# A change to a kernel

A Trainium2 kernel in raw Bass for eight cores. Each change is traced through the code before it is run; then its result is given, and at the end why.

## The inputs

From the reference program:

~~~python
kernel_name = 'mk_prb_d1_jaxref_1024_4d715f'
def setup_inputs(seed: int = 0):
    np.random.seed(seed)
    _w = jnp.asarray
    def _L0_attn_setup():
        import jax, jax.numpy as jnp
        import numpy as np
        NUM_HEADS = 16
        EPS = 1e-05
        key = jax.random.key(seed)
        ks = jax.random.split(key, 9)
        B, S, D = (2, 2048, 1024)
        s = 1.0 / np.sqrt(D)
        return {'x': jax.random.normal(ks[0], (B, S, D), dtype=jnp.float32), 'Wq': jax.random.uniform(ks[1], (D, D), jnp.float32, -s, s), 'bq': jax.random.uniform(ks[2], (D,), jnp.float32, -s, s), 'Wk': jax.random.uniform(ks[3], (D, D), jnp.float32, -s, s), 'bk': jax.random.uniform(ks[4], (D,), jnp.float32, -s, s), 'Wv': jax.random.uniform(ks[5], (D, D), jnp.float32, -s, s), 'bv': jax.random.uniform(ks[6], (D,), jnp.float32, -s, s), 'Wo': jax.random.uniform(ks[7], (D, D), jnp.float32, -s, s), 'bo': jax.random.uniform(ks[8], (D,), jnp.float32, -s, s)}
    _L0_attn_in = _L0_attn_setup()
    def _L0_ffn_setup():
        import jax, jax.numpy as jnp
        import numpy as np
        LN_EPS = 1e-12
        key = jax.random.key(seed)
        ks = jax.random.split(key, 8)
        B, S, H, I, E = (4, 2048, 1024, 4096, 8)
        sH = 1.0 / np.sqrt(H)
        sI = 1.0 / np.sqrt(I)
        return {'hidden_states': jax.random.normal(ks[0], (B, S, H), dtype=jnp.float32), 'Wr': jax.random.uniform(ks[1], (E, H), jnp.float32, -sH, sH), 'W1': jax.random.uniform(ks[2], (E, H, I), jnp.float32, -sH, sH), 'b1': jax.random.uniform(ks[3], (E, I), jnp.float32, -sH, sH), 'Wo': jax.random.uniform(ks[4], (I, H), jnp.float32, -sI, sI), 'bo': jax.random.uniform(ks[5], (H,), jnp.float32, -sI, sI), 'gamma': jnp.ones((H,), jnp.float32), 'beta': jnp.zeros((H,), jnp.float32)}
    _L0_ffn_in = _L0_ffn_setup()
    _d = {
        "L0_attn_x": _L0_attn_in["x"],
        "L0_attn_Wq": _L0_attn_in["Wq"],
        "L0_attn_bq": _L0_attn_in["bq"],
        "L0_attn_Wk": _L0_attn_in["Wk"],
        "L0_attn_bk": _L0_attn_in["bk"],
        "L0_attn_Wv": _L0_attn_in["Wv"],
        "L0_attn_bv": _L0_attn_in["bv"],
        "L0_attn_Wo": _L0_attn_in["Wo"],
        "L0_attn_bo": _L0_attn_in["bo"],
        "L0_ffn_Wr": _L0_ffn_in["Wr"],
        "L0_ffn_W1": _L0_ffn_in["W1"],
        "L0_ffn_b1": _L0_ffn_in["b1"],
        "L0_ffn_Wo": _L0_ffn_in["Wo"],
        "L0_ffn_bo": _L0_ffn_in["bo"],
        "L0_ffn_gamma": _L0_ffn_in["gamma"],
        "L0_ffn_beta": _L0_ffn_in["beta"],
    }
    _x0 = _d["L0_attn_x"]
    _d["L0_attn_x"] = jax.random.normal(jax.random.fold_in(jax.random.key(seed), 1), (4, 4096, 1024), dtype=_x0.dtype)
    del _x0
    return _d
~~~

## The kernel

This version passes the check below. Parts that the changes do not touch are left out, as marked.

~~~python
import numpy as np
import ml_dtypes
from contextlib import ExitStack
import concourse.bass as bass
import concourse.mybir as mybir
from concourse.bass_utils import run_bass_kernel_spmd
F32 = mybir.dt.float32
BF16 = mybir.dt.bfloat16
I32 = mybir.dt.int32
AF = mybir.ActivationFunctionType
ALU = mybir.AluOpType
AX = mybir.AxisListType.X
BF = ml_dtypes.bfloat16
D = 1024
S = 4096
T = 2048
NE = 8
NP = 8
CAP = 288
NSLOT = NE * CAP
NBLK = NSLOT // 128
NPASS = 8
XR = 864
HR = 768
EPS1 = 1e-5
EPS3 = 1e-12
def groups_first():
    out = []
    for k in range(4):
        out.append([("Q", k), ("K", k), ("K", 4 + k), ("V", k), ("NQ", k), ("NK", k),
                    ("V", 4 + k), ("NK", 4 + k)])
# ... lines 32 to 40 stand in the diff
def n_units(kind):
    return 8 if kind in ("Q", "K", "V") else 1
def base_of(g):
    return 32 * g + (1 if g >= 2 else 0)
# ... lines 45 to 62 stand in the diff
    x_h = nc.dram_tensor("xseq", [S, D], F32, kind="ExternalInput").ap()
    wq_h = nc.dram_tensor("wq_c", [NP, 128, 1024], F32, kind="ExternalInput").ap()
    wk_h = nc.dram_tensor("wk_c", [NP, 128, 1024], F32, kind="ExternalInput").ap()
    wv_h = nc.dram_tensor("wv_c", [NP, 128, 1024], F32, kind="ExternalInput").ap()
# ... lines 67 to 70 left out
    bo_h = nc.dram_tensor("bo_b", [128, D], F32, kind="ExternalInput").ap()
    bo2_h = nc.dram_tensor("bo2_b", [128, D], F32, kind="ExternalInput").ap()
    ga_h = nc.dram_tensor("ga_b", [128, D], F32, kind="ExternalInput").ap()
    be_h = nc.dram_tensor("be_b", [128, D], F32, kind="ExternalInput").ap()
    y_h = nc.dram_tensor("y", [T, D], F32, kind="ExternalOutput").ap()
    xn_scr = nc.dram_tensor("xn_scr", [T, D], BF16, kind="Internal").ap()
    xb_scr = nc.dram_tensor("xb_scr", [T, D], F32, kind="Internal").ap()
    res_scr = nc.dram_tensor("res_scr", [T, D], F32, kind="Internal").ap()
# ... lines 79 to 91 left out
    cb[:, 256:384] = np.triu(np.ones((128, 128)))
# ... lines 93 to 95 left out
    ctx = ExitStack()
    with ctx:
        E = ctx.enter_context
        def sb(stack, name, cols, dt):
            return stack.enter_context(nc.sbuf_tensor(name, [128, cols], dt))
        constf = sb(ctx, "constf", 144, F32)
        constb = sb(ctx, "constb", 384, BF16)
        small = sb(ctx, "small", 344, F32)
        idf, w8, ecol = constf[:, 0:128], constf[:, 128:136], constf[:, 136:144]
        idb, bones, up = constb[:, 0:128], constb[:, 128:256], constb[:, 256:384]
        wrt, b1s = small[:, 0:64], small[:, 64:320]
        bqs, bks, bvs = small[:, 320:328], small[:, 328:336], small[:, 336:344]
        epsA = sb(ctx, "epsA", 1, F32)
        epsC = sb(ctx, "epsC", 1, F32)
        bn = [sb(ctx, f"bn{j}", 12, F32) for j in range(2)]
        mv = [sb(ctx, f"mv{j}", 2, F32) for j in range(2)]
        sd = [sb(ctx, f"sd{j}", 1, F32) for j in range(2)]
        rs = [sb(ctx, f"rs{j}", 1, F32) for j in range(2)]
        nmr = [sb(ctx, f"nmr{j}", 1, F32) for j in range(2)]
        nta = sb(ctx, "nta", 1, F32)
        ntb = sb(ctx, "ntb", 1, F32)
        mx = sb(ctx, "mx", 12, F32)
        mq = sb(ctx, "mq", 1, F32)
        mk = sb(ctx, "mk", 1, F32)
        msw = sb(ctx, "msw", 1, F32)
        msi = sb(ctx, "msi", 1, I32)
        negm = [sb(ctx, f"negm{j}", 1, F32) for j in range(2)]
        desti = sb(ctx, "desti", 16, I32)
        tokid = sb(ctx, "tokid", 16, I32)
# ... lines 125 to 131 stand in the diff
        wo2 = sb(ctx, "wo2", 32 * 1024, BF16)
        st_a = ExitStack()
        O_u = sb(st_a, "O_u", 16 * 1024, BF16)
        wo = sb(st_a, "wo", 8 * 1024, BF16)
        st_a.close()
        st_a = ExitStack()
        xtf = [sb(st_a, f"xtf{j}", D, F32) for j in range(2)]
# ... lines 139 to 141 left out
        xe = [sb(st_a, f"xe{j}", D, BF16) for j in range(4)]
        xb = [sb(st_a, f"xb{j}", D, F32) for j in range(2)]
        rb = [sb(st_a, f"rb{j}", D, F32) for j in range(2)]
        gas = sb(st_a, "gas", D, F32)
        bes = sb(st_a, "bes", D, F32)
# ... lines 147 to 151 left out
        sums = sb(st_w, "sums", 512, F32)
        rec = sb(st_w, "rec", 512, F32)
        ones = sb(st_w, "ones", 128, BF16)
# ... lines 155 to 158 left out
        oh = sb(st_w, "oh", 128, BF16)
# ... lines 160 to 169 left out
        w1r = [sb(ctx, f"w1r{j}", 2048, BF16) for j in range(4)]
        st_b = ExitStack()
        KT = [None, None]
        QT = [None, None]
        V = [None, None]
        KT[0] = sb(st_b, "KT0", S, BF16)
        QT[0] = sb(st_b, "QT0", T, BF16)
        V[0] = sb(st_b, "V0", 32 * 192, BF16)
        wqkv = [sb(st_b, f"wqkv{j}", 3072, BF16) for j in range(2)]
        sqq = sb(st_b, "sqq", 2048, BF16)
        st_c = ExitStack()
# ... lines 181 to 187 stand in the diff
        xnb = [sb(st_c, f"xnb{j}", D, BF16) for j in range(2)]
        xt = [sb(st_c, f"xt{j}", D, F32) for j in range(4)]
# ... lines 190 to 199 stand in the diff
        def ps(stack, name, cols, dt):
            return stack.enter_context(nc.psum_tensor(name, [128, cols], dt))
        pa = ExitStack()
        sc = [ps(pa, f"sc{j}", 1024, F32) for j in range(2)]
        acc = [ps(pa, f"acc{j}", 512, F32) for j in range(2)]
        fb = [ps(pa, f"fb{j}", 512, F32) for j in range(2)]
# ... lines 206 to 216 left out
        def sem(name):
            return E(nc.semaphore(name))
        s_cst = sem("s_cst")
        s_bos = sem("s_bos")
# ... lines 221 to 234 left out
        s_F = sem("s_F")
        s_E = sem("s_E")
        s_E0 = sem("s_E0")
        s_sqr = sem("s_sqr")
# ... lines 239 to 245 stand in the diff
        s_d = sem("s_d")
        s_lg = sem("s_lg")
        s_oh = sem("s_oh")
        s_dst = sem("s_dst")
# ... lines 250 to 256 left out
        s_ob = sem("s_ob")
# ... lines 258 to 262 left out
        s_rs = [sem(f"s_rs{j}") for j in range(2)]
        s_gb = sem("s_gb")
# ... lines 265 to 288 left out
        idx = [index_of(g) for g in range(NP)]
        plans = [fill_plan(g) for g in range(NP - 1)]
        n_groups = base_of(NP)
        pos_last = {g: max(idx[g].values()) for g in range(NP)}
        out_ve, out_se, n_ve, n_se = {}, {}, 0, 0
        for g in range(NP):
            for key, f in sorted(idx[g].items(), key=lambda kv: kv[1]):
                if g == 0 and key[0] in ("Q", "K"):
                    n_se += 1
                    out_se[f] = n_se
                else:
                    n_ve += 1
                    out_ve[f] = n_ve
        done_at = []
# ... lines 303 to 311 stand in the diff
            if g == 0:
                return 3 * (i % 4) + (1 if kind == "NQ" else 2 if i < 4 else 3)
            return 12 + 3 * (g - 1) + (1 if kind == "NQ" else 2 if i < 4 else 3)
        def square_slot(g, key):
            kind, i = key
            if g == 0:
                return 0 if kind == "NQ" else 1 if i < 4 else 2
            return i % 4
        def blocks_of_step(e):
            lo = (CAP * (e - 1)) // 128 if e >= 1 else 0
            return list(range(lo, CAP * e // 128)) if e >= 1 else []
        def loads_of_step(e):
            if e + 1 >= NE:
                return []
            lo = -(-CAP * (e + 1) // 128)
            return list(range(lo, -(-CAP * (e + 2) // 128)))
        in_order = [("T", b) for b in range(3)]
        for e in range(NE + 1):
            outs = [(b, oc) for b in blocks_of_step(e) for oc in range(32)]
            for ic in range(32):
                if ic % 8 == 4 and ic // 8 >= 1 and ic // 8 - 1 < len(loads_of_step(e)):
                    in_order.append(("T", loads_of_step(e)[ic // 8 - 1]))
# ... lines 334 to 336 left out
        def sp_ffn_lists(sy, p):
            lo = p * NSLOT
            with nc.allow_non_contiguous_dma(reason="slot lists"):
                sy.dma_start(out=idxg[:, :], in_=perm_g[bass.ds(lo, NSLOT), :].rearrange(
                    "(b p) o -> p (b o)", p=128)).then_inc(f_ix, 16)
                sy.dma_start(out=idxs[:, :], in_=perm_s[bass.ds(lo, NSLOT), :].rearrange(
                    "(b p) o -> p (b o)", p=128)).then_inc(f_ix, 16)
        def sp_ffn_weights(sy):
            for k in range(NE * 16):
                if k >= 4:
                    sy.wait_ge(f_Z, 2 * (k - 4) + 2)
                sy.dma_start(out=w1r[k % 4][:, :], in_=w1bf[k]).then_inc(f_w[k % 4], 16)
# ... lines 349 to 353 left out
        def _(sy):
            for i in range(32):
                row = (i // 2) * 128 + (T if i % 2 else 0)
                if i >= 4:
                    sy.wait_ge(s_nm, i - 3)
                sy.dma_start(out=xt[i % 4][:, :], in_=x_h[row:row + 128, :]).then_inc(s_xl[i % 4], 16)
            sy.wait_ge(s_dst, 1)
            n = sy.value_load(npi[0:1, 0:1])
# ... lines 362 to 367 stand in the diff
            sy.wait_ge(s_O, 32)
            for j in range(4):
                sy.wait_ge(s_w1c[j], 16 * 32)
            for k in range(4):
# ... lines 372 to 383 stand in the diff
            with sy.If(n > 1):
                with sy.Fori(1, n) as p:
                    meet(sy)
                    sp_ffn_lists(sy, p)
                    sp_ffn_weights(sy)
# ... lines 389 to 394 left out
        def gp_gather_rows(ge, b):
            if b >= 2:
                ge.wait_ge(f_sc[b % 2], 16 * (b // 2))
            ge.indirect_dma_start(
                out=xb[b % 2][:, :], out_offset=None, in_=xb_scr[:, :],
                in_offset=bass.IndirectOffsetOnAxis(idxg[:, b:b + 1], 0)).then_inc(f_xb[b % 2], 16)
            ge.indirect_dma_start(
                out=rb[b % 2][:, :], out_offset=None, in_=res_scr[:, :],
                in_offset=bass.IndirectOffsetOnAxis(idxg[:, b:b + 1], 0)).then_inc(f_rb[b % 2], 16)
            ge.indirect_dma_start(
                out=xg[b % 2][:, :], out_offset=None, in_=x_h[0:T, :],
# ... lines 406 to 412 stand in the diff
            ge.tensor_tensor(out=rb[b % 2][:, :], in0=rb[b % 2][:, :], in1=xg[b % 2][:, :],
                             op=ALU.add).then_inc(f_xa, 1)
            ge.wait_ge(f_xa, b + 1)
            ge.tensor_tensor(out=rb[b % 2][:, :], in0=rb[b % 2][:, :], in1=bes[:, :],
                             op=ALU.add).then_inc(f_be, 1)
        def gp_scatter(ge, b):
            ge.wait_ge(f_o, b + 1)
            ge.indirect_dma_start(
                out=y_h[:, :], out_offset=bass.IndirectOffsetOnAxis(idxs[:, b:b + 1], 0),
                in_=xb[b % 2][:, :], in_offset=None,
                bounds_check=T - 1, oob_is_err=False).then_inc(f_sc[b % 2], 16)
        def gp_ffn(ge, first):
            nxt = 4
            for b in range(NBLK):
                while nxt < NBLK and in_order.index(("T", nxt - 4)) < in_order.index(("Y", b)):
                    gp_gather_xe(ge, nxt)
                    nxt += 1
                    if nxt == 6:
# ... lines 431 to 438 stand in the diff
                    for j in range(2):
                        gp_beta(ge, j)
                    while nxt < NBLK and in_order.index(("T", nxt - 4)) < in_order.index(("Y", b)):
# ... lines 442 to 448 left out
        def _(ge):
            def load_w(g):
                ge.dma_start(out=wqkv[g % 2][:, 0:1024], in_=wq_h[g]).then_inc(s_w[g % 2], 16)
                ge.dma_start(out=wqkv[g % 2][:, 1024:2048], in_=wk_h[g]).then_inc(s_w[g % 2], 16)
                ge.dma_start(out=wqkv[g % 2][:, 2048:3072], in_=wv_h[g]).then_inc(s_w[g % 2], 16)
            load_w(0)
            ge.memset(V[0][:, :].rearrange("p (c s) -> p c s", s=192)[:, :, 64:128], 1.0).then_inc(s_ms, 1)
            ge.memset(fillg[:, :], 0).then_inc(s_ms, 1)
            ge.memset(fills[:, :], T).then_inc(s_ms, 1)
            ge.memset(ones[:, :], 1.0).then_inc(s_ms, 1)
# ... lines 459 to 468 left out
            ge.memset(V[1][:, :].rearrange("p (c s) -> p c s", s=192)[:, :, 64:128], 1.0).then_inc(s_ms, 1)
# ... lines 470 to 478 left out
            for g in range(NP):
                if g + 2 < NP:
                    ge.wait_ge(s_F, pos_last[g] + 1)
                    load_w(g + 2)
                for c in range(16):
                    if c % 4 == 0:
                        ge.wait_ge(s_P, 128 * g + 8 * c + 1)
# ... lines 486 to 530 left out
        def te_block_in(te, b):
# ... lines 532 to 534 left out
            for kc in range(8):
                ins = te.transpose(xp[b % 2][:, kc * 128:(kc + 1) * 128],
                                   xe[b % 4][:, kc * 128:(kc + 1) * 128], idb[:, :])
            ins.then_inc(f_T, 1)
        def te_hidden(te, e, ic):
# ... lines 540 to 547 left out
            lo = (e * CAP) % XR
            for kc in range(8):
                ins = te.matmul(zp[z % 2][:, 0:CAP],
                                w1r[k % 4][:, kc * 256 + (ic % 2) * 128:kc * 256 + (ic % 2 + 1) * 128],
                                xeT[:, kc * XR + lo:kc * XR + lo + CAP],
                                start=(kc == 0), stop=(kc == 7))
            ins.then_inc(f_Z, 1)
        def te_out(te, b, ic):
# ... lines 556 to 559 left out
            lo = ic * HR + (b * 128) % HR
            for hb in range(2):
                ins = te.matmul(yp[b % 2][:, hb * 512:(hb + 1) * 512], hT[:, lo:lo + 128],
                                wo2[:, ic * 1024 + hb * 512:ic * 1024 + (hb + 1) * 512],
                                start=(ic == 0), stop=(ic == 31))
            if ic == 31:
                ins.then_inc(f_Y, 1)
        def te_ffn(te):
# ... lines 568 to 581 left out
            for hb in range(2):
                for ic in range(32):
                    lo = ic * HR + (b * 128) % HR
                    ins = te.matmul(yp[b % 2][:, hb * 512:(hb + 1) * 512], hT[:, lo:lo + 128],
                                    wo2[:, ic * 1024 + hb * 512:ic * 1024 + (hb + 1) * 512],
                                    start=(ic == 0), stop=(ic == 31))
# ... lines 588 to 598 stand in the diff
                    else:
                        te.wait_ge(s_E0, out_se[f - 2])
                if kind in ("Q", "K"):
                    off = 0 if kind == "Q" else 1024
                    ins = te.matmul(bank[:, :], w[:, off + u * 128:off + (u + 1) * 128],
                                    xnT[:, u * S + i * 512:u * S + (i + 1) * 512],
                                    start=(u == 0), stop=(u == 7))
                elif kind == "V":
                    j = u // 2
                    for kc in range((u % 2) * 4, (u % 2) * 4 + 4):
                        tok = (4 * i + j) * 128
                        ins = te.matmul(bank[:, j * 128:(j + 1) * 128],
# ... lines 611 to 627 stand in the diff
                a = i - 1
                if 0 <= a < 32:
                    te.wait_ge(s_nm, a + 1)
                    t = a // 2
                    if a % 2 == 0:
                        if t >= 2:
                            te.wait_ge(s_xf, t - 1)
                        for kc in range(8):
                            ins = te.transpose(tp1[t % 2][:, kc * 128:(kc + 1) * 128],
                                               xnf[t % 2][:, kc * 128:(kc + 1) * 128], idf[:, :])
                    else:
                        if t >= 1:
                            te.wait_ge(s_xp, t)
                        for kc in range(8):
                            ins = te.transpose(pb[:, kc * 128:(kc + 1) * 128],
                                               xnb[t % 2][:, kc * 128:(kc + 1) * 128], idb[:, :])
                    ins.then_inc(s_tr, 1)
                r = i - 3
                if 0 <= r < 32 and r % 2 == 0:
                    t = r // 2
                    te.wait_ge(s_xf, t + 1)
                    for kc in range(8):
                        ins = te.matmul(lgp[:, t * 8:(t + 1) * 8],
                                        xtf[t % 2][:, kc * 128:(kc + 1) * 128],
                                        wrt[:, kc * 8:(kc + 1) * 8], start=(kc == 0), stop=(kc == 7))
                    ins.then_inc(s_rt, 1)
                if i >= 10:
                    k = (i - 10) // 8
                    if k < 3:
                        todo = first[k][(i - 10) % 8:(i - 10) % 8 + 1]
                        at_first = (i - 10) % 8 == 0
                    else:
                        todo = first[3] if i == 35 else []
                        at_first = i == 35
                    if at_first:
                        te.wait_ge(s_w[0], 48)
                        te.wait_ge(s_xo, 4 * k + 4)
# ... lines 665 to 671 stand in the diff
                    if f in out_ve:
                        te.wait_ge(s_E, out_ve[f])
                    else:
                        te.wait_ge(s_E0, out_se[f])
                    seen[0] = f
            def scores(n):
                g, r = divmod(n, 128)
                qt, c = divmod(r, 32)
                copied(idx[g][("Q", qt)])
                copied(idx[g][("K", c // 4)])
                if n >= 2:
                    te.wait_ge(s_P, n - 1)
                for h in range(2):
                    ins = te.matmul(sc[n % 2][:, h * 512:(h + 1) * 512],
                                    KT[g % 2][h * 64:(h + 1) * 64, c * 128:(c + 1) * 128],
# ... lines 687 to 728 stand in the diff
            for tt in range(16):
                te.wait_ge(s_O, 29 + tt // 4)
                if tt >= 2:
                    te.wait_ge(s_ob, tt - 1)
                else:
                    te.wait_ge(s_P, 1024)
                for g in range(8):
                    for hb in range(2):
                        ins = te.matmul(yp[tt % 2][:, hb * 512:(hb + 1) * 512],
# ... lines 738 to 740 left out
                ins.then_inc(s_op, 1)
# ... lines 742 to 745 left out
            te.wait_ge(s_ob, 16)
# ... lines 747 to 753 left out
        def se_block_in(se, b):
# ... lines 755 to 757 left out
            lo = (b * 128) % XR
            n = min(128, XR - lo)
            if n < 128:
                se.activation(out=view[:, :, 0:128 - n], in_=src[:, :, n:128], func=AF.Copy)
            se.activation(out=view[:, :, lo:lo + n], in_=src[:, :, 0:n], func=AF.Copy).then_inc(f_X, 1)
        def se_gelu(se, e, ic):
            z = e * 32 + ic
            se.wait_ge(f_Z, z + 1)
            lo = (e * CAP) % HR
            n = min(CAP, HR - lo)
# ... lines 768 to 771 left out
            se.activation(out=hT[:, ic * HR + lo:ic * HR + lo + n], in_=zp[z % 2][:, 0:n],
# ... lines 773 to 782 left out
                se.wait_ge(f_vs, k + 1)
                se.activation(out=sd[j][:, :], in_=mv[j][:, 1:2], func=AF.Sqrt,
                              bias=epsC[:, :]).then_inc(f_sq, 1)
        @block.scalar
# ... lines 787 to 793 stand in the diff
                kind, i = key
                if kind not in ("Q", "K"):
                    return
                f = idx[0][key]
                dst, bias = (QT[0], bqs[:, 0:1]) if kind == "Q" else (KT[0], bks[:, 0:1])
                slot = 0 if kind == "Q" else 1 if i < 4 else 2
                se.wait_ge(s_F, f + 1)
                if i % 4 >= 1:
                    se.wait_ge(s_F, idx[0][{0: ("NQ", i - 1), 1: ("NK", i - 1), 2: ("NK", i - 1)}[slot]] + 1)
                se.activation(out=sqq[:, slot * 512:(slot + 1) * 512], in_=fb[f % 2][:, :],
                              func=AF.Square, bias=bias).then_inc(s_sqr, 1)
                se.activation(out=dst[:, i * 512:(i + 1) * 512], in_=fb[f % 2][:, :],
                              func=AF.Identity, bias=bias).then_inc(s_E0, 1)
            for i in range(36):
# ... lines 808 to 837 left out
                if 11 <= i < 35:
                    project(first[(i - 11) // 8][(i - 11) % 8])
            for key in first[3]:
                project(key)
            se.wait_ge(s_nm, 32)
            for n in range(1024):
# ... lines 844 to 853 stand in the diff
                se.activation(out=rt[tt][:, :], in_=rt[tt][:, :], func=AF.Identity,
                              bias=nmr[tt % 2][:, :], scale=rs[tt % 2][:, :]).then_inc(s_oa, 1)
            for tt in range(16):
                se.wait_ge(s_ob, tt + 1)
                se.activation(out=rt[tt][:, :], in_=rt[tt][:, :], func=AF.Relu).then_inc(s_rl, 1)
# ... lines 859 to 861 left out
                se.activation(out=sd[tt % 2][:, :], in_=mv[tt % 2][:, 1:2], func=AF.Sqrt,
                              bias=epsA[:, :]).then_inc(s_osq, 1)
                if tt >= 13:
# ... lines 865 to 871 stand in the diff
                    meet(se)
                    for b in range(3):
                        se_block_in(se, b)
                    se_ffn(se)
        def ve_ffn(ve, link):
            for b in range(NBLK):
                j = b % 2
                last = b == NBLK - 1
# ... lines 880 to 882 left out
                for h in range(2):
                    lo = h * 512
                    if last or h == 0:
                        ve.wait_ge(f_Y, b + 1 + (h if last else 0))
                        hi = lo + 512 if last else 1024
                        ins = ve.tensor_tensor(out=xb[j][:, lo:hi], in0=yp[j][:, lo:hi],
                                               in1=xb[j][:, lo:hi], op=ALU.add)
                        ins.then_inc(f_Ye, 1)
                        ve.wait_ge(f_Ye, b + 1 + (h if last else 0))
                    link(ve.bn_stats(out=bn[j][:, h * 6:h * 6 + 6], in_=xb[j][:, lo:lo + 512]))
                ins = ve.bn_aggr(out=mv[j][:, :], in_=bn[j][:, :].rearrange("p (c s) -> p c s", s=6))
                if b >= NBLK - 3:
                    k = b - (NBLK - 3)
                    ins.then_inc(f_vs, 1)
                    ve.wait_ge(f_vs, k + 1)
                else:
                    link(ins)
# ... lines 900 to 903 left out
                    for _ in range(3):
# ... lines 905 to 909 left out
                link(ve.scalar_tensor_tensor(out=xb[j][:, :], in0=xb[j][:, :], scalar=mv[j][:, 0:1],
# ... lines 911 to 915 left out
                ve.scalar_tensor_tensor(out=xb[j][:, :], in0=xb[j][:, :], scalar=rs[j][:, :],
                                        in1=rb[j][:, :], op0=ALU.mult, op1=ALU.add).then_inc(f_o, 1)
        @block.vector
        def _(ve):
            chain = [0]
            def link(ins):
                ins.then_inc(s_d, 1)
                chain[0] += 1
                ve.wait_ge(s_d, chain[0])
# ... lines 925 to 931 stand in the diff
                                     scalar1=bqs[:, g:g + 1], scalar2=None, op0=ALU.add).then_inc(s_E, 1)
                elif kind == "K":
                    ve.tensor_scalar(out=KT[g % 2][:, i * 512:(i + 1) * 512], in0=bank[:, :],
                                     scalar1=bks[:, g:g + 1], scalar2=None, op0=ALU.add).then_inc(s_E, 1)
                elif kind == "V":
                    ve.tensor_copy(
                        out=V[g % 2][:, :].rearrange("p (c h d) -> p c h d", h=3, d=64)[
                            :, 4 * i:4 * i + 4, 0:3:2, :],
                        in_=bank[:, :].rearrange("p (c h d) -> p c h d", h=2, d=64)).then_inc(s_E, 1)
                elif kind == "RT":
                    ve.tensor_copy(out=pc[:, :], in_=bank[:, 0:256]).then_inc(s_E, 1)
                else:
                    col = i if kind == "NQ" else 4 + i
                    ve.reduce_max(out=mx[:, col:col + 1], in_=bank[:, :], axis=AX).then_inc(s_E, 1)
            def square(src, lo, hi, slot):
                ve.tensor_tensor(out=sqq[:, slot * 512:slot * 512 + hi - lo], in0=src[:, lo:hi],
                                 in1=src[:, lo:hi], op=ALU.mult).then_inc(s_sqr, 1)
            def bound(g):
                f = max(idx[g][("NK", 7)], idx[g][("NQ", 3)])
                ve.wait_ge(s_E, out_ve[f])
# ... lines 952 to 959 left out
                if g >= 2:
                    ve.wait_ge(s_P, 128 * (g - 1))
# ... lines 962 to 966 left out
            first = groups_first()
            def prologue(key):
                if key[0] not in ("Q", "K"):
                    copy_out(0, key)
            for i in range(36):
# ... lines 972 to 996 left out
                if 11 <= i < 35:
                    prologue(first[(i - 11) // 8][(i - 11) % 8])
            ve.wait_ge(s_rt, 16)
            ve.tensor_copy(out=lg[:, :], in_=lgp[:, 0:128]).then_inc(s_lg, 1)
            for key in first[3]:
                prologue(key)
                if key == ("NK", 7):
                    bound(0)
            def choose():
                v3 = lg[:, :].rearrange("p (t e) -> p t e", e=8)
                e3 = eq[:, :].rearrange("p (t e) -> p t e", e=8)
                ve.wait_ge(s_lg, 1)
# ... lines 1009 to 1014 left out
                ve.tensor_tensor(out=oh[:, :].rearrange("p (e t) -> p t e", t=16), in0=e3,
                                 in1=lm[:, :].unsqueeze(2).to_broadcast([128, 16, 8]),
                                 op=ALU.is_equal).then_inc(s_oh, 1)
            def slots():
                f = idx[1][("RT", 0)]
                ve.wait_ge(s_E, out_ve[f])
                ve.wait_ge(s_ms, 6)
                ve.wait_ge(s_oh, 1)
# ... lines 1023 to 1028 left out
                link(ve.tensor_tensor(out=rk[:, :], in0=rk[:, :], in1=oh[:, :], op=ALU.mult))
                link(ve.tensor_reduce(out=rsel[:, :], in_=rv, axis=AX, op=ALU.add))
                o3 = oh[:, :].rearrange("p (e t) -> p e t", t=16)
# ... lines 1032 to 1041 left out
                link(ve.memset(cnp[:, :], 1.0))
                for k in range(1, NPASS):
                    link(ve.scalar_tensor_tensor(out=cnp[:, :], in0=cmx[:, :], scalar=float(CAP * k),
                                                 in1=cnp[:, :], op0=ALU.is_gt, op1=ALU.add))
# ... lines 1046 to 1056 stand in the diff
                if step == 0:
                    ve.wait_ge(s_cp, 2 * q + 2)
                    ve.tensor_copy(out=sums[0:64, :], in_=stA[64:128, :])
                    link(ve.tensor_copy(out=sums[64:128, :], in_=stB[0:64, :]))
                elif step <= 4:
                    lo = (step - 1) * 128
                    link(ve.reciprocal(out=rec[:, lo:lo + 128], in_=sums[:, lo:lo + 128]))
                elif step == 5:
# ... lines 1065 to 1067 left out
                else:
                    view = O_u[:, :].rearrange("p (t g c) -> p t g c", g=8, c=128)
                    ve.tensor_scalar(out=view[0:64, 4 * qt:4 * qt + 4, g, :],
                                     in0=stA[0:64, :].rearrange("p (t c) -> p t c", c=128),
                                     scalar1=bvs[0:64, g:g + 1], scalar2=None, op0=ALU.add)
                    ve.tensor_scalar(out=view[64:128, 4 * qt:4 * qt + 4, g, :],
# ... lines 1074 to 1080 stand in the diff
            ve.wait_ge(s_tr, 32)
            ve.wait_ge(s_xo, 16)
            choose()
            for n in range(1024):
# ... lines 1085 to 1092 stand in the diff
                    for key in done_at[g].get(r, []):
                        copy_out(g + 1, key)
                        f = idx[g + 1][key]
                        if key == ("K", 7):
                            ve.wait_ge(s_E, out_ve[f])
                            square(QT[(g + 1) % 2], 0, 2048, 0)
                        if key == ("NQ", 3):
                            square(KT[(g + 1) % 2], 0, 2048, 0)
                        if key == ("NK", 3):
                            square(KT[(g + 1) % 2], 2048, 4096, 0)
                        if key == ("NK", 7):
# ... lines 1104 to 1113 stand in the diff
                ve.scalar_tensor_tensor(out=nmr[tt % 2][:, :], in0=mv[tt % 2][:, 0:1], scalar=-1.0,
                                        in1=rs[tt % 2][:, :], op0=ALU.mult, op1=ALU.mult).then_inc(s_or, 1)
            for tt in range(16):
                ve.wait_ge(s_op, tt + 1)
                ve.tensor_tensor(out=rt[tt][:, :], in0=yp[tt % 2][:, :], in1=bos[:, :],
                                 op=ALU.add).then_inc(s_ob, 1)
# ... lines 1120 to 1124 left out
                ve.bn_stats(out=bn[tt % 2][:, 0:6], in_=rt[tt][:, 0:512])
                link(ve.bn_stats(out=bn[tt % 2][:, 6:12], in_=rt[tt][:, 512:1024]))
# ... lines 1127 to 1130 left out
            ve.wait_ge(s_gb, 48)
# ... lines 1132 to 1146 left out
def kernel(L0_attn_x, L0_attn_Wq, L0_attn_bq, L0_attn_Wk, L0_attn_bk,
# ... lines 1148 to 1164 left out
    def rows(b):
        return np.ascontiguousarray(np.broadcast_to(f(b, dtype=np.float32).reshape(1, D), (128, D)))
# ... lines 1167 to 1179 left out
    shared = dict(wq_c=qkv_lay(Wq), wk_c=qkv_lay(Wk), wv_c=qkv_lay(Wv), wo_c=wo_c,
                  w1_c=w1_c, wo2_c=wo2_c, small_c=small_c,
                  bo_b=rows(L0_attn_bo), bo2_b=rows(L0_ffn_bo), ga_b=rows(L0_ffn_gamma),
                  be_b=rows(L0_ffn_beta))
    in_maps = []
    for c in range(8):
# ... lines 1186 to 1190 left out
        in_maps.append(m)
# ... lines 1192 to 1201 left out
~~~

## The check

Each version is built for the chip and then run in the instruction-level simulator with its race detector on. The run must end, and the outputs must be finite and agree with the reference within bounds. A version can fail by a data race, a semaphore race, a deadlock, NaN or inf, wrong values, a read of memory that it has not written, or a refusal by the build. The simulator fills memory that was never written with NaN and refuses most reads of bytes that still belong to an earlier tile. The race detector takes semaphore waits and drains, with what follows from them, as order. Queue order serves between TensorE's matmuls and transposes, except in the row-tile case below; on another engine it does not order a compute instruction's write after an earlier compute instruction's read, whatever the distance. It also counts as data races, when nothing orders them, two engines on one PSUM bank and 32-partition quadrant, reads included; two matmuls from different row tiles of one tiling mode into one bank and quadrant; and two Pool instructions in which different Q7 cores both read or both write the same 16 partitions, the cores being counted from each operand's start partition. A wait on an engine's compute instruction covers its earlier compute instructions. Most reads of SBUF or PSUM bytes last written under another tensor's name are refused, padding included.

## Change 1, to the kernel above

~~~diff
--- before.py
+++ after.py
@@ -32,9 +32,9 @@
     return out
 def groups_fill(g):
     out = [("Q", i) for i in range(4)] + [("K", i) for i in range(8)]
-    out += [("V", 0)] + [("NQ", i) for i in range(4)] + [("V", 1), ("V", 2)]
-    out += [("NK", i) for i in range(4)] + [("V", 3), ("V", 4)]
-    out += [("NK", i) for i in range(4, 8)] + [("V", 5), ("V", 6), ("V", 7)]
+    out += [("V", 0), ("V", 1)] + [("NQ", i) for i in range(4)] + [("V", 2), ("V", 3)]
+    out += [("NK", i) for i in range(4)] + [("V", 4), ("V", 5)]
+    out += [("NK", i) for i in range(4, 8)] + [("V", 6), ("V", 7)]
     if g == 1:
         out.append(("RT", 0))
     return out
@@ -45,18 +45,25 @@
 def index_of(g):
     seq = [x for blk in groups_first() for x in blk] if g == 0 else groups_fill(g)
     return {key: base_of(g) + i for i, key in enumerate(seq)}
+def n_parts(kind):
+    return {"V": 4, "RT": 2}.get(kind, 1)
+def n_steps(kind):
+    return {"Q": 8, "K": 8, "V": 2}.get(kind, 1)
 def fill_plan(g):
     seq = groups_fill(g + 1)
-    units = [(key, u) for key in seq for u in range(n_units(key[0]))]
-    weight = [6.0 if n % 32 == 0 else 1.0 for n in range(128)]
-    total = sum(weight[:126])
-    plan, at, acc = [], 0, 0.0
-    for n in range(128):
-        acc += weight[n] if n < 126 else 0.0
-        upto = min(len(units), int(round(acc / total * len(units))))
-        plan.append(units[at:upto])
-        at = upto
-    assert at == len(units)
+    plan = [[] for _ in range(128)]
+    at = 0
+    for i in range(0, len(seq), 2):
+        two = tuple(seq[i:i + 2])
+        kind = two[0][0]
+        for part in range(n_parts(kind)):
+            n = n_steps(kind)
+            for phase in range(2):
+                for u in range(0, n, 2):
+                    plan[at] = [(two, part, phase, v) for v in range(u, min(u + 2, n))]
+                    at += 1
+        at += 1 if kind in ("NQ", "NK") else 2
+    assert at <= 128
     return plan
 def build():
     nc = bass.Bass("TRN2", target_bir_lowering=False)
@@ -125,7 +132,6 @@
         npi = sb(ctx, "npi", 1, I32)
         idxg = sb(ctx, "idxg", NBLK, I32)
         idxs = sb(ctx, "idxs", NBLK, I32)
-        bos = sb(ctx, "bos", D, F32)
         st_x = ExitStack()
         xnT = sb(st_x, "xnT", 8 * S, BF16)
         st_x.close()
@@ -181,7 +187,7 @@
         KT[1] = sb(st_c, "KT1", S, BF16)
         QT[1] = sb(st_c, "QT1", T, BF16)
         V[1] = sb(st_c, "V1", 32 * 192, BF16)
-        P = [sb(st_c, f"P{j}", 1024, BF16) for j in range(4)]
+        P = [sb(st_c, f"P{j}", 1024, BF16) for j in range(6)]
         st_c.close()
         st_c = ExitStack()
         xnf = [sb(st_c, f"xnf{j}", D, F32) for j in range(2)]
@@ -190,10 +196,13 @@
         st_c.close()
         st_b.close()
         st_b = ExitStack()
-        rt = [sb(st_b, f"rt{j}", D, F32) for j in range(16)]
+        rt = [sb(st_b, f"rt{j}", D, F32) for j in range(9)]
+        bos = sb(st_b, "bos", D, F32)
+        rt += [sb(st_b, f"rt{j}", D, F32) for j in range(9, 16)]
         st_b.close()
         st_b = ExitStack()
         hT = sb(st_b, "hT", 32 * HR, BF16)
+        bo2s = sb(st_b, "bo2s", D, F32)
         sb(st_b, "rt_tail", 8 * 1024, BF16)
         xg = [sb(st_b, f"xg{j}", D, F32) for j in range(2)]
         st_b.close()
@@ -239,7 +248,8 @@
         s_ng = sem("s_ng")
         s_S = sem("s_S")
         s_P = sem("s_P")
-        s_VA = sem("s_VA")
+        s_X = sem("s_X")
+        s_H = sem("s_H")
         s_V = sem("s_V")
         s_cp = sem("s_cp")
         s_O = sem("s_O")
@@ -303,9 +313,9 @@
         for g in range(NP - 1):
             at = {}
             for n in range(128):
-                for key, u in plans[g][n]:
-                    if u == n_units(key[0]) - 1:
-                        at.setdefault(n, []).append(key)
+                for two, part, phase, u in plans[g][n]:
+                    if (part, phase, u) == (n_parts(two[0][0]) - 1, 1, n_steps(two[0][0]) - 1):
+                        at.setdefault(n, []).extend(two)
             done_at.append(at)
         def squares_upto(g, key):
             kind, i = key
@@ -362,6 +372,7 @@
             sy.wait_ge(s_prm, 16 * 32)
             sp_ffn_lists(sy, 0)
             sy.wait_ge(s_F, n_groups)
+            sy.dma_start(out=bos[:, :], in_=bo_h[:, :]).then_inc(s_bos, 16)
             sy.wait_ge(s_wo2c, 16 * 8)
             for c in range(8):
                 sy.dma_start(out=wo2[:, c * 4096:(c + 1) * 4096], in_=wo2bf[c]).then_inc(s_wo2, 16)
@@ -372,12 +383,13 @@
                 sy.dma_start(out=w1r[k][:, :], in_=w1bf[k]).then_inc(f_w[k], 16)
             for tt in range(16):
                 sy.wait_ge(s_oa, tt + 1)
-                sy.dma_start(out=res_scr[tt * 128:(tt + 1) * 128, :], in_=rt[tt][:, :]).then_inc(s_rs[tt // 12], 16)
+                sy.dma_start(out=res_scr[tt * 128:(tt + 1) * 128, :], in_=rt[tt][:, :]).then_inc(s_rs[tt // 11], 16)
             sy.wait_ge(s_op, 16)
             sy.dma_start(out=gas[:, :], in_=ga_h[:, :]).then_inc(s_gb, 16)
             sy.dma_start(out=bes[:, :], in_=be_h[:, :]).then_inc(s_gb, 16)
-            sy.wait_ge(s_ob, 16)
-            sy.dma_start(out=bos[:, :], in_=bo2_h[:, :]).then_inc(s_gb, 16)
+            for j, cnt in enumerate((11, 5)):
+                sy.wait_ge(s_rs[j], 16 * cnt)
+            sy.dma_start(out=bo2s[:, :], in_=bo2_h[:, :]).then_inc(s_gb, 16)
             for k in range(4, NE * 16):
                 sy.wait_ge(f_Z, 2 * (k - 4) + 2)
                 sy.dma_start(out=w1r[k % 4][:, :], in_=w1bf[k]).then_inc(f_w[k % 4], 16)
@@ -406,7 +418,7 @@
                 in_offset=bass.IndirectOffsetOnAxis(idxg[:, b:b + 1], 0)).then_inc(f_xg[b % 2], 16)
         def gp_beta(ge, b):
             ge.wait_ge(f_xb[b % 2], 16 * (b // 2 + 1))
-            ge.tensor_tensor(out=xb[b % 2][:, :], in0=xb[b % 2][:, :], in1=bos[:, :],
+            ge.tensor_tensor(out=xb[b % 2][:, :], in0=xb[b % 2][:, :], in1=bo2s[:, :],
                              op=ALU.add).then_inc(f_b2, 1)
             ge.wait_ge(f_rb[b % 2], 16 * (b // 2 + 1))
             ge.wait_ge(f_xg[b % 2], 16 * (b // 2 + 1))
@@ -431,8 +443,8 @@
                         break
                 if b == 0:
                     if first:
-                        ge.wait_ge(s_rs[0], 16 * 12)
-                        ge.wait_ge(s_rs[1], 16 * 4)
+                        ge.wait_ge(s_rs[0], 16 * 11)
+                        ge.wait_ge(s_rs[1], 16 * 5)
                         ge.wait_ge(s_gb, 48)
                     for j in range(2):
                         gp_gather_rows(ge, j)
@@ -588,11 +600,11 @@
                 ins.then_inc(f_Y, 1)
         @block.tensor
         def _(te):
-            def unit(g, key, u):
+            def unit(key, u):
                 kind, i = key
-                f = idx[g][key]
+                f = idx[0][key]
                 bank = fb[f % 2]
-                w = wqkv[g % 2]
+                w = wqkv[0]
                 if u == 0 and f >= 2:
                     if f - 2 in out_ve:
                         te.wait_ge(s_E, out_ve[f - 2])
@@ -611,17 +623,55 @@
                                         xnT[:, kc * S + tok:kc * S + tok + 128],
                                         w[:, 2048 + kc * 128:2048 + (kc + 1) * 128],
                                         start=(kc == 0), stop=(kc == 7))
-                elif kind == "RT":
-                    te.wait_ge(s_oh, 1)
-                    te.matmul(bank[:, 0:128], up[:, :], oh[:, :], start=True, stop=True)
-                    ins = te.matmul(bank[:, 128:256], ones[:, :], oh[:, :], start=True, stop=True)
                 else:
-                    te.wait_ge(s_sqr, squares_upto(g, key))
-                    sl = square_slot(g, key)
+                    te.wait_ge(s_sqr, squares_upto(0, key))
+                    sl = square_slot(0, key)
                     ins = te.matmul(bank[:, :], bones[:, :], sqq[:, sl * 512:(sl + 1) * 512],
                                     start=True, stop=True)
                 if u == n_units(kind) - 1:
                     ins.then_inc(s_F, 1)
+            halves = [0]
+            def step(g, two, part, phase, u):
+                kind = two[0][0]
+                last = u == n_steps(kind) - 1
+                w = wqkv[g % 2]
+                if u == 0:
+                    if phase == 0 and part == 0:
+                        te.wait_ge(s_E, out_ve[idx[g][two[0]] - 1])
+                        if kind in ("NQ", "NK"):
+                            te.wait_ge(s_sqr, squares_upto(g, two[-1]))
+                        if kind == "RT":
+                            te.wait_ge(s_oh, 1)
+                    elif phase == 1:
+                        te.wait_ge(s_H, halves[0])
+                for k in range(u * 4, u * 4 + 4) if kind == "V" else range(1):
+                    for b, (_, i) in enumerate(two):
+                        r0 = 64 * ((b + phase + part) % 2)
+                        r1 = r0 + 64
+                        if kind in ("Q", "K"):
+                            off = (0 if kind == "Q" else 1024) + u * 128
+                            ins = te.matmul(fb[b][:, :], w[r0:r1, off:off + 128],
+                                            xnT[r0:r1, u * S + i * 512:u * S + (i + 1) * 512],
+                                            start=(phase == 0 and u == 0), stop=(phase == 1 and last))
+                        elif kind == "V":
+                            tok = (4 * i + part) * 128
+                            ins = te.matmul(fb[b][:, part * 128:(part + 1) * 128],
+                                            xnT[r0:r1, k * S + tok:k * S + tok + 128],
+                                            w[r0:r1, 2048 + k * 128:2048 + (k + 1) * 128],
+                                            start=(phase == 0 and k == 0), stop=(phase == 1 and k == 7))
+                        elif kind == "RT":
+                            m = ones if part else up
+                            ins = te.matmul(fb[b][:, part * 128:(part + 1) * 128], m[r0:r1, :], oh[r0:r1, :],
+                                            start=(phase == 0), stop=(phase == 1))
+                        else:
+                            sl = square_slot(g, (kind, i))
+                            ins = te.matmul(fb[b][:, :], bones[r0:r1, :], sqq[r0:r1, sl * 512:(sl + 1) * 512],
+                                            start=(phase == 0), stop=(phase == 1))
+                        if last and phase == 1 and part == n_parts(kind) - 1 and (kind != "V" or k == 7):
+                            ins.then_inc(s_F, 1)
+                if last and phase == 0:
+                    ins.then_inc(s_H, 1)
+                    halves[0] += 1
             te.wait_ge(s_cst, 16 * 4)
             first = groups_first()
             for i in range(36):
@@ -665,7 +715,7 @@
                         te.wait_ge(s_xp, 4 * k + 4)
                     for key in todo:
                         for u in range(n_units(key[0])):
-                            unit(0, key, u)
+                            unit(key, u)
             seen = [-1]
             def copied(f):
                 if f > seen[0]:
@@ -687,42 +737,56 @@
                                     QT[g % 2][h * 64:(h + 1) * 64, qt * 512:(qt + 1) * 512],
                                     start=True, stop=True)
                 ins.then_inc(s_S, 1)
+            def values(n, rows, h, x):
+                c = n % 32
+                lo = rows * 64
+                first = rows == 0 if h == x else rows == 1
+                return te.matmul(acc[h][:, :],
+                                 V[(n // 128) % 2][lo:lo + 64, c * 192 + h * 64:c * 192 + h * 64 + 128],
+                                 P[n % 6][lo:lo + 64, h * 512:(h + 1) * 512],
+                                 start=(c == 0 and first), stop=(c == 31 and not first))
             te.wait_ge(s_xf, 16)
             te.wait_ge(s_ms, 7)
             scores(0)
             scores(1)
-            for n in range(1024):
+            for p in range(513):
+                n = 2 * p
+                a = n - 2
                 g, r = divmod(n, 128)
-                c = r % 32
-                q = n // 32
-                plan = plans[g][r] if g < NP - 1 else []
-                early, late = (plan[:4], plan[4:]) if c == 0 else ([], plan)
+                x = (p + 1) % 2
+                plan = [plans[g][r], plans[g][r + 1]] if g < NP - 1 else [[], []]
                 if r == 0 and g < NP - 1:
                     te.wait_ge(s_w[(g + 1) % 2], 48 * ((g + 1) // 2 + 1))
-                te.wait_ge(s_P, n + 1)
                 if n + 2 < 1024:
+                    te.wait_ge(s_P, n + 1)
                     scores(n + 2)
-                for key, u in early:
-                    unit(g + 1, key, u)
-                copied(idx[g][("V", c // 4)])
-                if n == 0:
-                    te.wait_ge(s_lg, 1)
-                if c == 0 and q >= 1:
-                    te.wait_ge(s_cp, 2 * q - 1)
-                ins = te.matmul(acc[0][:, :], V[g % 2][:, c * 192:c * 192 + 128], P[n % 4][:, 0:512],
-                                start=(c == 0), stop=(c == 31))
-                if c == 31:
-                    ins.then_inc(s_VA, 1)
-                if c == 0:
-                    for key, u in late[:2]:
-                        unit(g + 1, key, u)
-                    late = late[2:]
-                    if q >= 1:
-                        te.wait_ge(s_cp, 2 * q)
-                te.matmul(acc[1][:, :], V[g % 2][:, c * 192 + 64:c * 192 + 192], P[n % 4][:, 512:1024],
-                          start=(c == 0), stop=(c == 31)).then_inc(s_V, 1)
-                for key, u in late:
-                    unit(g + 1, key, u)
+                if a >= 0:
+                    te.wait_ge(s_P, a + 2)
+                    copied(idx[a // 128][("V", (a % 32) // 4)])
+                    if a == 0:
+                        te.wait_ge(s_lg, 1)
+                    if a % 32 == 0 and a > 0:
+                        for two, part, phase, u in plan[0]:
+                            step(g + 1, two, part, phase, u)
+                        plan[0] = []
+                        te.wait_ge(s_cp, 2 * (a // 32))
+                    values(a, 0, x, x)
+                    values(a, 1, 1 - x, x)
+                    values(a + 1, 0, x, x)
+                    values(a + 1, 1, 1 - x, x).then_inc(s_X, 1)
+                for two, part, phase, u in plan[0]:
+                    step(g + 1, two, part, phase, u)
+                if n + 3 < 1024:
+                    te.wait_ge(s_P, n + 2)
+                    scores(n + 3)
+                if a >= 0:
+                    te.wait_ge(s_X, p)
+                    values(a, 0, 1 - x, x)
+                    values(a, 1, x, x)
+                    values(a + 1, 0, 1 - x, x)
+                    values(a + 1, 1, x, x).then_inc(s_V, 1)
+                for two, part, phase, u in plan[1]:
+                    step(g + 1, two, part, phase, u)
             te.wait_ge(s_wo, 16)
             te.wait_ge(s_E, n_ve)
             te.wait_ge(s_cp, 64)
@@ -787,7 +851,6 @@
         def _(se):
             for dst, src in [(constf, cf_c), (constb, cb_c), (small, sm_h), (tokid, tok_c)]:
                 se.dma_start(out=dst[:, :], in_=src[:, :]).then_inc(s_cst, 16)
-            se.dma_start(out=bos[:, :], in_=bo_h[:, :]).then_inc(s_bos, 16)
             xview = xnT[:, :].rearrange("p (k r) -> p k r", r=S)
             first = groups_first()
             def project(key):
@@ -844,10 +907,10 @@
                 g = n // 128
                 if n % 128 == 0:
                     se.wait_ge(s_ng, g + 1)
-                if n >= 4:
-                    se.wait_ge(s_V, n - 3)
+                if n >= 6 and n % 2 == 0:
+                    se.wait_ge(s_V, n // 2 - 2)
                 se.wait_ge(s_S, n + 1)
-                se.activation(out=P[n % 4][:, :], in_=sc[n % 2][:, :], func=AF.Exp,
+                se.activation(out=P[n % 6][:, :], in_=sc[n % 2][:, :], func=AF.Exp,
                               bias=negm[g % 2][:, :], scale=0.125).then_inc(s_P, 1)
             def o_apply(tt):
                 se.wait_ge(s_or, tt + 1)
@@ -865,7 +928,7 @@
                     se_block_in(se, tt - 13)
             o_apply(15)
             n = se.value_load(npi[0:1, 0:1])
-            se.wait_ge(s_rs[0], 16 * 12)
+            se.wait_ge(s_rs[0], 16 * 11)
             se_ffn(se)
             with se.If(n > 1):
                 with se.Fori(1, n) as _p:
@@ -925,7 +988,7 @@
             def copy_out(g, key):
                 kind, i = key
                 f = idx[g][key]
-                bank = fb[f % 2]
+                bank = fb[(f - base_of(g)) % 2]
                 ve.wait_ge(s_F, f + 1)
                 if kind == "Q":
                     ve.tensor_scalar(out=QT[g % 2][:, i * 512:(i + 1) * 512], in0=bank[:, :],
@@ -1046,11 +1109,10 @@
                 link(ve.tensor_copy(out=npi[:, :], in_=cnp[:, :]))
                 ve.tensor_copy(out=desti[:, :], in_=dsel[:, :]).then_inc(s_dst, 1)
             def drain(q):
-                ve.wait_ge(s_VA, q + 1)
+                ve.wait_ge(s_V, 16 * (q + 1))
                 if q >= 1:
                     ve.wait_ge(s_O, q)
                 ve.tensor_copy(out=stA[:, :], in_=acc[0][:, :]).then_inc(s_cp, 1)
-                ve.wait_ge(s_V, 32 * (q + 1))
                 ve.tensor_copy(out=stB[:, :], in_=acc[1][:, :]).then_inc(s_cp, 1)
             def divide(q, step):
                 g, qt = divmod(q, 4)
@@ -1074,7 +1136,7 @@
                                      in0=stB[64:128, :].rearrange("p (t c) -> p t c", c=128),
                                      scalar1=bvs[64:128, g:g + 1], scalar2=None,
                                      op0=ALU.add).then_inc(s_O, 1)
-            steps_at = {2: 0, 5: 1, 8: 2, 11: 3, 14: 4, 17: 5, 19: 6}
+            steps_at = {3: 0, 6: 1, 9: 2, 12: 3, 15: 4, 18: 5, 20: 6}
             for j in range(2):
                 ve.wait_ge(s_xns[j], 16 * 8)
                 ve.wait_ge(s_xbs[j], 16 * 8)
@@ -1085,8 +1147,8 @@
                 g, r = divmod(n, 128)
                 c = r % 32
                 q = n // 32
-                if c == 31:
-                    drain(q)
+                if q >= 1 and c == 1:
+                    drain(q - 1)
                 if q >= 1 and c in steps_at:
                     divide(q - 1, steps_at[c])
                 if g < NP - 1:
@@ -1104,10 +1166,11 @@
                             bound(g + 1)
                         if key == ("RT", 0):
                             slots()
+            drain(31)
             for step in range(7):
                 divide(31, step)
             ve.wait_ge(s_bos, 16)
-            ve.wait_ge(s_V, 1024)
+            ve.wait_ge(s_V, 512)
             def o_scale(tt):
                 ve.wait_ge(s_osq, tt + 1)
                 link(ve.reciprocal(out=rs[tt % 2][:, :], in_=sd[tt % 2][:, :]))
~~~

### Trace

1. Hunks in order.
 - `groups_fill`: V keys reordered into pairs. `fill_plan`: a slot holds `(two, part, phase, u)`.
 - SBUF: `bos` leaves `ctx`; `P` goes from 4 to 6; `bos` sits between `rt8` and `rt9`; `bo2s` is new after `hT`.
 - `s_VA` is replaced by `s_X` and `s_H`; `done_at` follows the pairs.
 - SP loads `bos` after `s_F`, splits `s_rs` 11/5, and loads `bo2s` after both. Pool reads `bo2s`.
 - TensorE: `unit` serves group 0 only; `step` and `values` are 64-row matmuls on `fb` and `acc`; the loop goes by pairs.
 - ScalarE: `P[n % 6]`, `s_V` halved, 11 stores. VectorE: `copy_out` bank, `drain`, `steps_at`, `s_V` 512.

2. Plan length. The order is Q01, Q23, K01 to K67, V01, NQ01, NQ23, V23, NK01, NK23, V45, NK45, NK67, V67, and RT for group 1. Every pair has one kind. A Q/K pair takes 2 phases of 4 slots plus a gap of 2, so six pairs take 60. A V pair takes 4 parts of 2 slots plus 2, so four take 40. A norm pair takes 2 plus 1, so six take 18. That makes 118; RT adds 4+2, giving 124, and `assert at <= 128` holds. Each fill still has 32 keys (33 with RT), so `base_of` is right.

3. Do banks agree? `step` writes `fb[b]`; `copy_out` reads `fb[(f - base_of(g)) % 2]`. For g=2 the base is 65 and Q0 maps to 0. RT is position 32, bank 0. In group 0 the base is 0, so `f % 2` stands for `unit` and `project`. They agree.

4. Different row tiles in one bank of `fb`? Rows are `64 * ((b + phase + part) % 2)`. Part 0, phase 0: fb[0] from rows 0, fb[1] from rows 64. Phase 1 swaps them after `te.wait_ge(s_H, halves[0])`; the increment is on the last matmul of phase 0, and the Trainium skill's TensorE page says matmuls complete in program order. Part 1, phase 0 gives fb[0] rows 64, the tile just used, so queue order serves. Part 3 behaves likewise. A new pair first waits `s_E` for the key before `two[0]`, whose copy follows both matmuls; for group 1 that is f=31, NK7, in `out_ve`. Closed.

5. Sums in `fb`. Start is phase 0 at the first k; phase 1 adds the other 64 rows. V parts share a bank, and the next part's start clears bits of the whole bank, but the previous part has both phases in by then. For V, `u` 0 and 1 cover k 0 to 7. `s_F` rises once per key at phase 1's end, b=0 then b=1, matching f order; the total is 257 = `base_of(8)`. RT adds up rows 0–63 and 64–127 of `up` and `ones`.

6. Row tiles on `acc`. At p=1, x=0: rows 0 to acc[0], rows 64 to acc[1], for a=0 and 1; then `s_X` reaches 1 and `te.wait_ge(s_X, p)` is met. The second half sends rows 0 to acc[1] and rows 64 to acc[0]. At p=2, x=1: rows 0 to acc[1] and rows 64 to acc[0], the same tiles as just before. At p=17, a=32, x=0 again, and p=16's second half (x=1) used rows 0 on acc[0]. At p=512 the wait is 512 after 512 increments. Start at c=0 goes to rows 0 for acc[0] and rows 64 for acc[1], each the first write of its bank; `scores` keeps one row tile per bank. Every change of tile has a wait.

7. `acc` against VectorE. `drain(q-1)` runs at n=32q+1 after `s_V` 16q, reached at p=16q. TensorE at p=16q+1 waits `s_cp` 2q before the next start. Could it lock? The steps run early there (slots 2, 34, 66 and 98) begin no pair, so none waits `s_E`; slot 34 waits `s_H`, on TensorE's own matmuls, and the others have no wait. At n=32q+1 VectorE first drains on `s_V` 16q, which p=16q gave before `plan[1]`. No cycle. `drain(31)` needs 512, the last value.

8. P ring. Exp n=6 writes P[0] after `s_V` 1, which follows values of 0 and 1; n=7 writes P[1] under the same wait. n=8 needs 2, from p=2. The last, n=1022, needs 509. TensorE at p=3 wants `s_P` 7, which needs `s_V` 1 from p=1 and `scores(6)` from p=2, both issued before. `scores(n+2)` and `scores(n+3)` wait `s_P` n+1 and n+2, freeing each `sc` slot. Scores end at 1023 with p=510.

9. `copied`. At a=124, `scores(128)` may already have set `seen` to f=32, skipping V7 (f=30); `s_E` for f=32 covers it. K7 of group 0 (26) may be skipped after V3 (27), but `s_P` waits cover ScalarE's earlier projections.

10. `sqq`. The square after K7 precedes NQ in `squares_upto`; the square at NQ3 overwrites `sqq` after NQ3's `s_F`, which covers NQ2's matmul. NK3 and the next square are alike.

11. Overlays, in bytes from the start of `st_b`. KT0 0, QT0 8192, V0 12288, wqkv 24576, sqq 36864, KT1 40960, QT1 49152, V1 53248, P 65536 to 77824. rt0–8 0 to 36864; bos 36864 to 40960; rt9–15 40960 to 69632. hT 0 to 49152; bo2s 49152 to 53248, which is rt11; tail to 69632; xg to 77824. The later set also ends at 77824. The old end was 73728 with 4096 for `bos` below, so the peak is unchanged.

12. `bos` over `sqq`: SP issues it after `s_F` 257, so every norm matmul has read `sqq`, and those followed the squares. VectorE waits `s_bos` 16 before reading.

13. `rt` over KT, QT, V and P: VectorE waits `s_V` 512, after all TensorE reads; its own squares' reads are ordered through `s_sqr`.

14. `hT` over rt0–10 and `bos`: ScalarE waits `s_rs[0]` 176, and `tt // 11` puts exactly 0–10 there. The last read of `bos` raises `s_ob` 16, which ScalarE waits for. `bo2s` over rt11: SP waits both counts, 11 and 5, so that store has landed. Pool waits `s_rs` 176 and 80 and `s_gb` 48 (gas, bes, bo2s), then reads `bo2s` or gathers into `xg`. xg lies on P2–P5, past rt15.

15. Does SP's added `s_rs` wait lock? The stores need `s_oa`, and the first four w1 chunks are already issued; nothing up to `o_apply(15)` needs chunk 4. Left-out lines that might name `s_V` or `s_VA` cannot be checked; no printed line keeps an old count.

16. No fault followed. The riskiest access is the second half of `values`, putting another row tile into an `acc` bank; `te.wait_ge(s_X, p)` closes it. The forecast is a pass.

Verdict before the run: it passes the check (chance of passing: 85 in 100).

### Result

The version passed the check. It also gave the right result on a Trainium2 chip.

## Why change 1 passed

A near version failed with a data race:

~~~text
PsumBankConflict: PSUM bank conflict (core 0): PE WRITE(fb0) and the earlier PE WRITE(fb0) both use PSUM bank 6, partitions 0-31, and nothing orders them: the earlier instruction is PE instruction #1339 and engine PE is only synchronized with PE instructions through #1318. PSUM collision: two Tensor Engine matmuls from different row tiles (stationary operands at SBUF partitions 64 and 0, tiling mode 64x128) write the same PSUM bank quadrant (partitions 0-127 and 0-127) without ordering. The PE array runs different row tiles of one tiling mode concurrently; on trn2 this is NRT error 1004 (PSUM_COLLISION) at 4 or more fp32 columns per matmul and silently wrong sums at 1-2 columns.
[cut]
~~~

From that version to this one:

~~~diff
--- before.py
+++ after.py
@@ -388,4 +388,7 @@
             sy.dma_start(out=gas[:, :], in_=ga_h[:, :]).then_inc(s_gb, 16)
             sy.dma_start(out=bes[:, :], in_=be_h[:, :]).then_inc(s_gb, 16)
+            for j, cnt in enumerate((11, 5)):
+                sy.wait_ge(s_rs[j], 16 * cnt)
+            sy.dma_start(out=bo2s[:, :], in_=bo2_h[:, :]).then_inc(s_gb, 16)
             for k in range(4, NE * 16):
                 sy.wait_ge(f_Z, 2 * (k - 4) + 2)
@@ -443,5 +446,4 @@
                         ge.wait_ge(s_rs[0], 16 * 11)
                         ge.wait_ge(s_rs[1], 16 * 5)
-                        ge.dma_start(out=bo2s[:, :], in_=bo2_h[:, :]).then_inc(s_gb, 16)
                         ge.wait_ge(s_gb, 48)
                     for j in range(2):
@@ -645,5 +647,5 @@
                 for k in range(u * 4, u * 4 + 4) if kind == "V" else range(1):
                     for b, (_, i) in enumerate(two):
-                        r0 = 64 * ((b + phase) % 2)
+                        r0 = 64 * ((b + phase + part) % 2)
                         r1 = r0 + 64
                         if kind in ("Q", "K"):
~~~

The new `step` splits each 128-row product into two 64-row matmuls, so one `fb` bank gets writes from two row tiles. The easiest place to break is the passage from one V or RT part to the next, where `step` has no wait: `te.wait_ge(s_H, halves[0])` is met only at phase 1, and the `s_E` wait only at phase 0 of part 0. The line that keeps it right is `r0 = 64 * ((b + phase + part) % 2)`. For `fb[0]`, part 0 runs rows 0 then rows 64; part 1 runs rows 64 then rows 0. Within a V or RT pair the tile therefore changes only at a phase boundary, after `s_H`.

The near version has `(b + phase) % 2`. There part 0 ends on rows 64 of `fb[0]` and part 1 begins on rows 0, with no wait between that covers part 0's phase 1; the loop's `s_P` and `s_X` waits reach only earlier matmuls. Its message names just that: two writes of fb0, from partitions 64 and 0, with PE synchronized only through #1318 while the earlier write is #1339. The pair is likely the first V pair's part 0, phase 1 against part 1, phase 0. The rule is in the message and in the skill's PSUM page. The near version also lacked SP's `bo2s` load after both `s_rs` waits; what its Pool load alone would have done is not run.

The trace in hindsight. The forecast was right. Step 4 decided it: it followed the row tile of `fb[0]` across phase and part and closed the boundary by the `part` term, the line the near version lacks. Step 6 did the same for `acc` with `te.wait_ge(s_X, p)`. The recounts hold: 60 + 40 + 18 + 6 = 124 slots, `s_F` 257, `s_V` 512, overlay end 77824 bytes. In step 8, n=6 needs `s_V` 1 and n=1022 needs 509, as stated. No step's conclusion is false; in step 9 `scores(128)` carries `seen` past f=32 to f=36, K0 of group 1, which covers V7 as well. Step 15 left open any unseen user of the old `s_V` or `s_VA` counts in left-out lines. The pass settles that doubt, and the chip run gave the right result.

To carry over. When a matmul is split into row tiles of one tiling mode that share a PSUM bank and quadrant, list the row tile of every successive write to each bank across all loop levels, and find a wait or an explicit drain at each change of tile, part boundaries included.
